# A change to a kernel

A Trainium2 kernel in Tile. Each change is traced through the code before it is run; then its result is given, and at the end why.

## The inputs

The reference program's inputs, by name, type and shape:

~~~text
x: float32 [4, 512, 512]
ctx_2048: float32 [4, 64, 512]
itok_Sx4_0_63: int32 [512, 4]
g_xattn: float32 [2]
g_ffn: float32 [2]
L0_xattn_desc_router: float32 [64, 512]
L0_xattn_W_q: float32 [512, 512]
L0_xattn_b_q: float32 [512]
L0_ffn_gate_w: float32 [32, 512]
L0_ffn_bias: float32 [32]
L0_ffn_w_gate: float32 [32, 256, 512]
L0_ffn_w_up: float32 [32, 256, 512]
L0_ffn_w_down: float32 [32, 512, 256]
L0_ffn_sg: float32 [256, 512]
L0_ffn_su: float32 [256, 512]
L0_ffn_sd: float32 [512, 256]
L1_ffn_router_w: float32 [8, 512]
L1_ffn_gate_w: float32 [8, 512, 352]
L1_ffn_up_w: float32 [8, 512, 352]
L1_ffn_down_w: float32 [8, 352, 512]
L1_ffn_s_gate_w: float32 [512, 704]
L1_ffn_s_gate_b: float32 [704]
L1_ffn_s_up_w: float32 [512, 704]
L1_ffn_s_up_b: float32 [704]
L1_ffn_s_down_w: float32 [704, 512]
L1_ffn_s_down_b: float32 [512]
~~~

## The kernel

This version passes the check below. Parts that the changes do not touch are left out, as marked.

~~~python
import math
from contextlib import ExitStack
import concourse.bass as bass
import concourse.tile as tile
from concourse import mybir
from concourse._compat import with_exitstack
from concourse.masks import make_identity
F32 = mybir.dt.float32
I32 = mybir.dt.int32
AF = mybir.ActivationFunctionType
ALU = mybir.AluOpType
AX = mybir.AxisListType
PSUM = bass.MemoryType.PSUM
DRAM = bass.MemoryType.DRAM
P = 128
B, S, D = 4, 512, 512
T = B * S
NT = T // P
TB = S // P
DC = D // P
N = 64
KSET = 4
HEADS = 16
HD = D // HEADS
# ... lines 25 to 27 left out
HC = CAP - P
NT2 = 3 * E0 // 2
NSLOT = E0 * CAP
E1, I1 = 8, 352
NT4 = (2 * T + E1 * (P - 1)) // P
NTS = 2 * T // P + E1 // 2
NCOL4 = E1 * T // P
NROW = 9
NYK = 7
NW = 3
WROW = 2 * DC * I1
GROUPS = [[TB * b + g for b in range(B)] for g in range(TB)]
EARLY = 2
PLACE = {t: (g, j) for g, ts in enumerate(GROUPS) for j, t in enumerate(ts)}
EPS = 1e-5
BIG = 3.0e38
SENT = -3.3e38
HIT = 3.3e38
EXP = [1.000000032258689, 0.4999999419164143, 0.16666430800008777, 0.041668004726484326,
       0.008374195651311374, 0.0013843606757282282]
ATANH = [2.0000000079251326, 0.6666631453227477, 0.4002491838338203, 0.2796046659571802,
# ... lines 49 to 58 left out
):
    nc = tc.nc
    V, A, G, PE = nc.vector, nc.scalar, nc.gpsimd, nc.tensor
    const = ctx.enter_context(tc.tile_pool(name="const", bufs=1))
    dram = ctx.enter_context(tc.tile_pool(name="dram", bufs=1, space=DRAM))
    sm = ctx.enter_context(tc.tile_pool(name="sm", bufs=2))
    work = ctx.enter_context(tc.tile_pool(name="work", bufs=2))
    ps_t = ctx.enter_context(tc.tile_pool(name="ps_t", bufs=2, space=PSUM))
    ps = ctx.enter_context(tc.tile_pool(name="ps", bufs=2, space=PSUM))
    h_dram = dram.tile([T, D + E0], F32, name="h_dram")
    y_dram = dram.tile([NSLOT + P, D], F32, name="y_dram")
    cnt_dram = dram.tile([(NT + 1) * E0, P], F32, name="cnt_dram")
    h4_dram = dram.tile([T, D], F32, name="h4_dram")
    slot_dram = dram.tile([E1 * T, 2], F32, name="slot_dram")
    y4_dram = dram.tile([2 * T, D], F32, name="y4_dram")
    xs = [const.tile([P, D], F32, name=f"x{t}") for t in range(NT)]
    lnT = [const.tile([P, DC, S], F32, name=f"lnT{g}") for g in range(B)]
    descT_sb = const.tile([P, DC, N], F32, name="descT_sb")
    nc.sync.dma_start(out=descT_sb, in_=descT)
    wq_sb = []
    for ec in range(DC):
        wq = work.tile([P, D], F32, name=f"wq{ec}", tag="row", bufs=NROW)
        nc.sync.dma_start(out=wq, in_=w_q[ec * P : (ec + 1) * P, :])
        wq_sb.append(wq)
    itok_sb = const.tile([P, TB, KSET], I32, name="itok_sb")
    nc.sync.dma_start(out=itok_sb, in_=itok.rearrange("(s p) k -> p s k", p=P))
    bq_sb = const.tile([P, DC], F32, name="bq_sb")
    nc.sync.dma_start(out=bq_sb, in_=b_q)
    gx = const.tile([P, 2], F32, name="gx")
    nc.sync.dma_start(out=gx, in_=g_xattn.partition_broadcast(P))
    gf = const.tile([P, 2], F32, name="gf")
    nc.sync.dma_start(out=gf, in_=g_ffn.partition_broadcast(P))
    ctx_sb = const.tile([P, B // 2, D], F32, name="ctx_sb")
    gate0_sb = const.tile([P, DC, E0], F32, name="gate0_sb")
    bias0_sb = const.tile([P, E0], F32, name="bias0_sb")
    gate1_sb = const.tile([P, DC, E1], F32, name="gate1_sb")
# ... lines 95 to 108 left out
    ident = const.tile([P, P], F32, name="ident")
    make_identity(nc, ident)
    ones = const.tile([P, P], F32, name="ones")
    V.memset(ones, 1.0)
    tri = const.tile([P, P], F32, name="tri")
# ... lines 114 to 117 left out
    inv_n = const.tile([P, P], F32, name="inv_n")
    V.memset(inv_n, 1.0 / N)
    tokid = const.tile([P, NT], I32, name="tokid")
    G.iota(tokid, pattern=[[P, NT]], base=0, channel_multiplier=1)
    tok1 = const.tile([P, NT], F32, name="tok1")
    G.tensor_scalar(tok1, tokid, 1.0, None, ALU.add)
    scope12 = ExitStack()
    sm12 = scope12.enter_context(tc.tile_pool(name="sm12", bufs=1))
    tri1 = sm12.tile([P, P], F32, name="tri1")
    G.tensor_tensor(tri1, tri, ident, ALU.add)
    ident2 = sm12.tile([P, N], F32, name="ident2")
    G.tensor_tensor(ident2, ident[:, :N], ident[:, N:], ALU.add)
    iota_i = sm12.tile([P, N], I32, name="iota_i")
    G.iota(iota_i, pattern=[[1, N]], base=0, channel_multiplier=0)
    iota_f = sm12.tile([P, N], F32, name="iota_f")
    G.tensor_copy(iota_f, iota_i)
    NQ = NT2 // 3
    slot_no = const.tile([P, NQ, 3], F32, name="slot_no")
# ... lines 136 to 140 left out
    odd = const.tile([P, NQ, 3], F32, name="odd")
# ... lines 142 to 144 left out
    expert_i = sm12.tile([P, NQ, 3], I32, name="expert_i")
    G.iota(expert_i, pattern=[[2, NQ], [0, 3]], base=0, channel_multiplier=0)
    expert = const.tile([P, NQ, 3], F32, name="expert")
    G.tensor_copy(expert, expert_i)
    G.tensor_tensor(expert, expert, odd, ALU.add)
    neg4e = const.tile([P, NQ, 3], F32, name="neg4e")
    G.tensor_scalar(neg4e, expert, -float(P // E0), None, ALU.mult)
    zrow_i = sm12.tile([P, NQ, 2], I32, name="zrow_i")
    G.iota(zrow_i, pattern=[[-3 * P, NQ], [-2 * P, 2]], base=NSLOT, channel_multiplier=1)
    zrow = sm12.tile([P, NQ, 2], F32, name="zrow")
    G.tensor_copy(zrow, zrow_i)
    back = sm12.tile([P, NQ, 2], F32, name="back")
    G.memset(back, 0.0)
    G.memset(back[:, :, 1], float(CAP))
    wbuf = [const.tile([P, WROW + 3 * D], F32, name=f"wbuf{w}") for w in range(NW)]
    def rsqrt_near(y, w, a):
        q = w[1]
        V.tensor_scalar(y.bitcast(I32), a.bitcast(I32), -0.5, 1597463007.0, ALU.mult, ALU.add)
        V.tensor_tensor(w[0], y, y, ALU.mult)
        V.tensor_tensor(w[0], w[0], a, ALU.mult)
        V.tensor_scalar(q, w[0], 0.375, -1.25, ALU.mult, ALU.add)
        V.tensor_tensor(q, q, w[0], ALU.mult)
        V.scalar_tensor_tensor(y, q, 1.875, y, ALU.add, ALU.mult)
    def rsqrt(a, n, tag):
        y = sm.tile([P, n], F32, name=f"rs_{tag}", tag=f"rs_{n}")
        w = sm.tile([P, 2, n], F32, name=f"rw_{tag}", tag=f"rw_{n}")
        rsqrt_near(y, (w[:, 0], w[:, 1]), a)
        w = w[:, 0]
        V.tensor_tensor(w, y, y, ALU.mult)
        V.scalar_tensor_tensor(w, w, -0.5, a, ALU.mult, ALU.mult)
        V.scalar_tensor_tensor(y, w, 1.5, y, ALU.add, ALU.mult)
        return y
    def exp_parts(e, c, m, q):
        magic = 12582912.0
        V.tensor_scalar(c, c, -87.0, None, ALU.max)
        V.tensor_scalar(m, c, 1.4426950408889634, magic, ALU.mult, ALU.add)
        V.tensor_scalar(m, m, magic, None, ALU.subtract)
        V.scalar_tensor_tensor(c, m, -0.693359375, c, ALU.mult, ALU.add)
        V.scalar_tensor_tensor(c, m, 2.12194440e-4, c, ALU.mult, ALU.add)
        V.tensor_scalar(q, c, EXP[-1], None, ALU.mult)
        for a in EXP[-2::-1]:
            V.scalar_tensor_tensor(q, q, a, c, ALU.add, ALU.mult)
        V.tensor_scalar(c.bitcast(I32), m, 127.0, 8388608.0, ALU.add, ALU.mult)
        V.scalar_tensor_tensor(e, q, 1.0, c, ALU.add, ALU.mult)
    def exp_neg(e, a, n, tag):
        m = sm.tile([P, n], F32, name=f"em_{tag}", tag=f"em_{tag}")
        q = sm.tile([P, n], F32, name=f"eq_{tag}", tag=f"eq_{tag}")
        exp_parts(e, a, m, q)
    def transposed(dst, src, name, part=slice(0, P)):
        pt = ps_t.tile([P, DC, P], F32, name=name, tag="pt")
        for c in range(DC):
            PE.transpose(pt[:, c, :], src[:, c * P : (c + 1) * P], ident)
        A.copy(dst, pt[:, :, part])
    def top_picks(s, k, width, v8, rep, mr):
        n = s.shape[1]
        for j in range(n):
            V.max(out=v8[:, j, :], in_=s[:, j, :width])
        V.tensor_copy(rep[:, :, :k], v8[:, :, :k])
        for j in range(n):
            V.match_replace(
                out=mr[:, j, :], in_to_replace=rep[:, j, :], in_values=s[:, j, :], imm_value=HIT
            )
    before = ExitStack()
    ENG = mybir.EngineType
    before.enter_context(tc.manual_schedule(engines={ENG.PE, ENG.DVE, ENG.Activation}))
    inv_sqrt_d = 1.0 / math.sqrt(D)
    NP = 2 * TB
    def tiles2(p):
        return [GROUPS[2 * p + a][k] for k in range(B) for a in range(2)]
    zero = work.tile([P, D], F32, name="zero", tag="row", bufs=NROW)
    G.memset(zero, 0.0)
    full = sm12.tile([E0, P], F32, name="full")
# ... lines 217 to 220 left out
    chain = sm12.tile([P, 7, NP * E0], F32, name="chain")
    flat = chain.rearrange("p a n -> p (a n)")
    itok_f = sm12.tile([P, TB, KSET], F32, name="itok_f")
    V.tensor_copy(itok_f, itok_sb)
    mask, bm = chain[:, 0, :].rearrange("p (g n) -> p g n", n=N), sm12.tile([P, TB, N], F32, name="bm")
# ... lines 226 to 232 left out
    pm = ps.tile([P, D], F32, name="pm", tag="g")
# ... lines 234 to 239 left out
    pb = ps.tile([1, N], F32, name="pb", tag="u")
# ... lines 241 to 244 left out
    msum = sm12.tile([P, 1], F32, name="msum")
    mrow = work.tile([P, D], F32, name="mrow", tag="sg")
# ... lines 247 to 249 left out
    bq_desc = sm12.tile([1, N], F32, name="bq_desc")
    V.tensor_copy(bq_desc, pb)
    pmt = ps.tile([P, DC + 1, N], F32, name="pmt", tag="u")
# ... lines 253 to 255 left out
    mT = sm12.tile([P, DC, N], F32, name="mT")
# ... lines 257 to 261 left out
    s1 = sm12.tile([P, NP, N + 6], F32, name="s1")
    G.memset(s1[:, :, N:], SENT)
    v1, rep1 = [sm12.tile([P, NP, 8], F32, name=n) for n in ("v1", "rep1")]
    G.memset(rep1, SENT)
    PARTS = [[0], [1], [2, 3]]
    stats1, scores1, wa1, gates1 = {}, {}, {}, {}
    def tiles1(u):
        return [t for g in PARTS[u] for t in GROUPS[g]]
    def look1(u):
        n = len(tiles1(u))
        s6 = sm12.tile([P, n, 6], F32, name=f"s61_{u}", tag="s61")
        mv = stats1[u] = sm12.tile([P, n, 2], F32, name=f"mv1_{u}", tag=f"mv1_{u}")
        for j, t in enumerate(tiles1(u)):
            V.bn_stats(s6[:, j, :], xs[t])
            V.bn_aggr(mv[:, j, :], s6[:, j, :])
    def score1(p):
        pss = ps.tile([P, S], F32, name=f"pss{p}", tag="g")
# ... lines 279 to 284 left out
        sT = work.tile([P, S], F32, name=f"sT{p}", tag="sg")
        A.copy(sT, pss)
        scores1[p] = ps_t.tile([P, B, 2 * N], F32, name=f"pst{p}", tag="pt")
        for k in range(B):
            PE.transpose(scores1[p][:, k, :], sT[:, k * P : (k + 1) * P], ident)
    def pick1(u):
        na = len(PARTS[u])
        n = B * na
        a = sm12.tile([P, 5, n], F32, name=f"a1_{u}", tag="a1", bufs=2)
# ... lines 294 to 314 left out
        wa = wa1[u] = sm12.tile([P, n, N], F32, name=f"wa{u}", tag=f"wa{n}")
# ... lines 316 to 319 left out
    norms2 = [sm12.tile([P, 5, NP], F32, name=f"n2_{p}") for p in range(2)]
    def mix1(u):
# ... lines 322 to 324 left out
        pw = ps_t.tile([P, na, 2, P], F32, name=f"pw{u}", tag="pt")
# ... lines 326 to 329 left out
        wT = work.tile([P, 2, 2, P], F32, name=f"wT{u}", tag="xnT", bufs=3)
        A.copy(wT[:, :na], pw)
        def sums(kk, a):
            for r in range(2):
                k = 2 * kk + r
                j, i = B * a + k, 2 * k + off + a
                t = tiles1(u)[j]
                po = ps.tile([P, D], F32, name=f"po1_{t}", tag="ou"[(kk * na + a) % 2])
                h = slice(r * N, (r + 1) * N)
                PE.matmul(po, lhsT=wT[h, a, kk, :], rhs=ctx_sb[h, kk, :], start=True, stop=True)
                V.scalar_tensor_tensor(
                    xs[t], po, gates1[u][:, j : j + 1], xs[t], ALU.mult, ALU.add, accum_out=a5[:, 4, i : i + 1]
                )
        def means(c):
            V.tensor_scalar(a5[:, 0, c], a5[:, 4, c], -1.0 / D, None, ALU.mult)
        def squares(i):
            t = tiles2(p)[i]
            sq = work.tile([P, S], F32, name=f"sq{t}", tag="sg")
            A.activation(sq, xs[t], AF.Square, bias=a5[:, 0, i : i + 1], accum_out=a5[:, 1, i : i + 1])
# ... lines 349 to 357 left out
    def cols(t):
        g, j = PLACE[t]
        return lnT[g][:, :, j * P : (j + 1) * P]
    def norm2(p):
        nm, ss, va, nb, _ = [norms2[p][:, j, :] for j in range(5)]
        V.tensor_scalar(va, ss, 1.0 / D, EPS, ALU.mult, ALU.add)
        rs = rsqrt(va, NP, f"b{p}")
        V.tensor_tensor(nb, nm, rs, ALU.mult)
        norms2[p] = rs, nb
    def turn2(p):
        rs, nb = norms2[p]
        for j, t in enumerate(tiles2(p)):
            h = work.tile([P, D], F32, name=f"h{t}", tag="row", bufs=NROW)
            V.tensor_scalar(h, xs[t], rs[:, j : j + 1], nb[:, j : j + 1], ALU.mult, ALU.add)
            nc.sync.dma_start(out=h_dram[t * P : (t + 1) * P, :D], in_=h)
            transposed(cols(t), h, f"pth{t}")
    lgs = {}
    def logits2(p):
        pl = ps.tile([P, S], F32, name=f"pl{p}", tag="u")
# ... lines 377 to 382 left out
        lT = work.tile([P, S], F32, name=f"lT{p}", tag="sg")
        A.copy(lT[: 2 * E0, :], pl[: 2 * E0, :])
        plt = ps_t.tile([P, B, 2 * E0], F32, name=f"plt{p}", tag="pt")
        for k in range(B):
            PE.transpose(plt[:, k, :], lT[: 2 * E0, k * P : (k + 1) * P], ident[: 2 * E0, : 2 * E0])
        lgs[p] = sm12.tile([P, NP * E0], F32, name=f"lg{p}", tag="lg", bufs=2)
        A.copy(lgs[p], plt.rearrange("p k e -> p (k e)"))
    s2 = sm12.tile([P, NP, E0 + 2], F32, name="s2")
    G.memset(s2[:, :, E0:], SENT)
    v2, rep2 = [sm12.tile([P, NP, 8], F32, name=n) for n in ("v2", "rep2")]
    G.memset(rep2, SENT)
    sel2 = sm12.tile([P, B, TB, E0], F32, name="sel2")
    rows2 = sm12.tile([P, B, TB, E0], F32, name="rows2")
    G.memset(rows2[:, :, 0, :], 0.0)
    def gate2(p):
        lg, (w, u, z, c, m, q, _) = lgs[p], [chain[:, j, :] for j in range(7)]
# ... lines 399 to 433 left out
        r = sm12.tile([P, NP], F32, name=f"r2_{p}", tag="r2")
# ... lines 435 to 437 left out
        wts = sm12.tile([P, B, 2, E0], F32, name=f"wts{p}", tag="wts")
# ... lines 439 to 444 left out
    def load_w0(w, wgu_d, wd_d):
        wgu = wbuf[w % NW][:, : 2 * DC * I0].rearrange("p (c i) -> p c i", c=DC)
        wd = wbuf[w % NW][:, 2 * DC * I0 :][:, : I0 // P * D].rearrange("p (c d) -> p c d", d=D)
        nc.sync.dma_start(out=wgu, in_=wgu_d)
        nc.sync.dma_start(out=wd, in_=wd_d)
        return wgu, wd
    lim = const.tile([P, 2], F32, name="lim")
# ... lines 452 to 455 left out
    def shared0(g, wgu, wd, early):
        it = work.tile([P, I0 // P, S], F32, name=f"it0s_{g}", tag="it")
        for ic in range(I0 // P):
            pg = ps.tile([P, S], F32, name=f"pg0s_{g}_{ic}", tag="g")
            pu = ps.tile([P, S], F32, name=f"pu0s_{g}_{ic}", tag="u")
# ... lines 461 to 466 left out
            sg = work.tile([P, 512], F32, name=f"sg0s_{g}_{ic}", tag="sg")
            A.activation(sg, pg, AF.Silu)
            if early:
                A.mul(it[:, ic, :], pu, gf[:, 0:1])
                G.tensor_tensor(it[:, ic, :], it[:, ic, :], sg, ALU.mult)
                G.tensor_scalar(it[:, ic, :], it[:, ic, :], lim[:, 0:1], lim[:, 1:2], ALU.min, ALU.max)
            else:
                V.scalar_tensor_tensor(it[:, ic, :], sg, gf[:, 0:1], pu, ALU.mult, ALU.mult)
                V.tensor_scalar(it[:, ic, :], it[:, ic, :], lim[:, 0:1], lim[:, 1:2], ALU.min, ALU.max)
            yield
        for j, t in enumerate(GROUPS[g]):
            po = ps.tile([P, D], F32, name=f"po0s_{t}", tag="o")
            if early:
                PE.matmul(po, lhsT=ident, rhs=xs[t], start=True, stop=False)
            for ic in range(I0 // P):
                PE.matmul(
                    po, lhsT=it[:, ic, j * P : (j + 1) * P], rhs=wd[:, ic, :],
                    start=(ic == 0 and not early), stop=(ic == I0 // P - 1),
                )
# ... lines 486 to 489 left out
            yield
    def run(steps):
        for _ in steps:
            pass
    ws0 = load_w0(0, wsgu0, wsd0)
    mix = [mix1(u) for u in range(len(PARTS))]
    score1(0)
    look1(0)
    run(pick1(0))
    look1(1)
    next(mix[0])
    next(mix[0])
    score1(1)
    run(pick1(1))
    look1(2)
    next(mix[1])
# ... lines 506 to 509 left out
    turn2(0)
    run(pick)
    logits2(0)
    for _ in range(2):
# ... lines 514 to 521 left out
    turn2(1)
    run(route0)
    logits2(1)
    run(early0)
    next(early1)
    next(early1)
    for _ in range(4):
        next(route1)
    upto = sm12.tile([P, B + 1, E0], F32, name="upto")
    G.memset(upto[:, 0, :], 0.0)
    row_sum = sm12.tile([P, B, E0], F32, name="row_sum")
# ... lines 533 to 536 left out
    ptot = ps.tile([P, NT, E0], F32, name="ptot", tag="g")
    prior = rows2.rearrange("p k j e -> p (k j) e")
    PE.matmul(ptot[:, : NT - 1, :], lhsT=ones, rhs=prior[:, 1:, :], start=True, stop=True)
    PE.matmul(ptot[:, NT - 1, :], lhsT=ones, rhs=upto[:, B, :], start=True, stop=True)
    run(route1)
    pcnt = ps.tile([P, B, P], F32, name="pcnt", tag="u")
    for k in range(B):
        PE.matmul(pcnt[:, k, :], lhsT=sel2[:, k, :, :], rhs=tri1, start=True, stop=False)
        PE.matmul(pcnt[:, k, :], lhsT=rows2[:, k, :, :], rhs=ones, start=False, stop=True)
    counts = work.tile([P, B, P], F32, name="counts", tag="row", bufs=NROW)
    A.copy(counts, pcnt)
    nc.sync.dma_start(out=cnt_dram[: NT * E0, :].rearrange("(k p) t -> p k t", p=P), in_=counts)
    ppos = ps.tile([P, NT, E0], F32, name="ppos", tag="o")
# ... lines 550 to 552 left out
    in_tile = sm12.tile([P, 2, E0], F32, name="in_tile")
# ... lines 554 to 556 left out
    lookf = sm12.tile([P, NQ, 3], F32, name="lookf")
# ... lines 558 to 561 left out
    look2 = const.tile([P, NT2], I32, name="look2")
    V.tensor_copy(look2, lookf.rearrange("p q r -> p (q r)"))
    tok2 = const.tile([P, NT2], F32, name="tok2")
# ... lines 565 to 569 left out
    get2 = const.tile([P, NT2], I32, name="get2")
    rows_of = const.tile([P, NT, 8], I32, name="rows_of")
# ... lines 572 to 583 left out
    V.tensor_tensor(key2, key2, kept2, ALU.mult)
    run(early1)
    before.close()
    by_hand = ExitStack()
# ... lines 588 to 590 left out
    def views4(w):
        wgu = wbuf[w % NW][:, :WROW].rearrange("p (a c i) -> p a c i", a=2, c=DC)
        return wgu, wbuf[w % NW][:, WROW:].rearrange("p (c d) -> p c d", d=D)
    chunks = [(0, P), (P, P), (2 * P, I1 - 2 * P)]
    def load_shared4(u, w):
        wgu, wd = views4(w)
        nc.sync.dma_start(out=wgu[:, 0], in_=wsg1[u])
        nc.sync.dma_start(out=wgu[:, 1], in_=wsu1[u])
        wd_d = wsd1[u]
        nc.sync.dma_start(out=wd[:, 0:2, :], in_=wd_d[0 : 2 * P, :].rearrange("(c p) d -> p c d", p=P))
        nc.sync.dma_start(out=wd[: I1 - 2 * P, 2, :], in_=wd_d[2 * P :, :])
        if u == 0:
            nc.sync.dma_start(out=wd[I1 - 2 * P : I1 - 2 * P + 1, 2, :], in_=sdb1[None, :])
    W4 = 2 + E0
    W5 = W4 + 1 + NTS
    weights, rows0, xbTs, sgs, its = {}, {}, {}, {}, {}
    def parts0(i):
        q, r = divmod(i, 3)
        if r == 1:
            return [(slice(0, HC), 2 * q), (slice(HC, P), 2 * q + 1)]
        return [(slice(0, P), 2 * q + r // 2)]
    def weights0(i):
        for _, e in parts0(i):
            if e not in weights:
                weights[e] = load_w0(1 + e, wgu0[e], wd0[e])
    FIND = [range(0, 2), range(2, 4)] + [range(i, i + 4) for i in range(4, NT2, 4)]
    found = {}
    def find0(k):
        found[k] = work.tile([P, 4, P], F32, name=f"found{k}", tag="xn")
        for j, i in enumerate(FIND[k]):
            G.indirect_dma_start(
                out=found[k][:, j, :],
                out_offset=None,
                in_=cnt_dram[:, :],
                in_offset=bass.IndirectOffsetOnAxis(ap=look2[:, i : i + 1], axis=0),
                bounds_check=(NT + 1) * E0 - 1,
                oob_is_err=False,
            )
            yield
    def count0(k):
        c, n, f = slice(FIND[k][0], FIND[k][-1] + 1), len(FIND[k]), found.pop(k)
        V.tensor_tensor(f[:, :n], f[:, :n], slots2[:, c, None].to_broadcast([P, n, P]), ALU.is_le)
        tok = tok2[:, c]
        ct = sm.tile([P, 4], F32, name=f"ct{k}", tag="ct")
        V.tensor_reduce(ct[:, :n], f[:, :n], AX.X, ALU.add)
        V.tensor_tensor(tok, tok, ct[:, :n], ALU.add)
        V.tensor_scalar(get2[:, c], tok, float(T - 1), None, ALU.min)
    def get0(i):
        rows0[i] = work.tile([P, D + E0], F32, name=f"xb{i}", tag="row", bufs=NROW)
        G.indirect_dma_start(
            out=rows0[i],
            out_offset=None,
            in_=h_dram[:, :],
            in_offset=bass.IndirectOffsetOnAxis(ap=get2[:, i : i + 1], axis=0),
            bounds_check=T - 1,
            oob_is_err=False,
        )
    def in0(i):
        xbTs[i] = work.tile([P, DC, P], F32, name=f"xbT{i}", tag="xnT", bufs=3)
        transposed(xbTs[i], rows0[i], f"ptb{i}")
    def up0(i):
        xbT, xb = xbTs.pop(i), rows0.pop(i)
        gu = ps.tile([P, 2 * I0], F32, name=f"gu{i}", tag="g")
# ... lines 654 to 659 left out
        sg = work.tile([P, 512], F32, name=f"sgb{i}", tag="sg")
# ... lines 661 to 666 left out
    def turn0(i):
        pt = ps.tile([P, I0 // P, P], F32, name=f"ptj{i}", tag="u")
        sg = sgs.pop(i)
        for ic in range(I0 // P):
            PE.transpose(pt[:, ic, :], sg[:, ic * P : (ic + 1) * P], ident)
        its[i] = work.tile([P, I0 // P, P], F32, name=f"itb{i}", tag="it")
        A.copy(its[i], pt)
    def down0(i):
        it = its.pop(i)
        po = ps.tile([P, D], F32, name=f"pob{i}", tag="o")
        for ic in range(I0 // P):
            for p_, e in parts0(i):
                PE.matmul(
                    po[p_, :], lhsT=it[:, ic, p_], rhs=weights[e][1][:, ic, :],
                    start=(ic == 0), stop=(ic == I0 // P - 1),
                )
        y = work.tile([P, D], F32, name=f"y{i}", tag="row", bufs=NROW)
        V.tensor_copy(y, po)
        return y
    def mean3(b):
        pmn = ps.tile([P, D], F32, name=f"pmn{b}", tag="o")
        h = slice(b % 2 * N, (b % 2 + 1) * N)
        PE.matmul(pmn, lhsT=inv_n[h, :], rhs=ctx_sb[h, b // 2, :], start=True, stop=True)
        for t in range(b * TB, (b + 1) * TB):
            n = N if t % TB == TB - 1 else P
            V.scalar_tensor_tensor(xs[t][:n, :], pmn[:n, :], gx[:n, 1:2], xs[t][:n, :], ALU.mult, ALU.add)
    for i in range(3):
        weights0(i)
    for k in range(2):
        run(find0(k))
    count0(0)
    get0(0)
# ... lines 699 to 701 left out
    get0(3)
    run(find0(2))
    k2 = sm12.tile([P, NT, 8], F32, name="k2")
    for t in range(NT):
# ... lines 706 to 735 left out
    c4 = ctx.enter_context(tc.tile_pool(name="c4", bufs=1))
    sm4 = ctx.enter_context(tc.tile_pool(name="sm4", bufs=2))
    TURN = [0, 1, 3, 2]
    T2 = 2 * TB
    s4, mr4 = [[c4.tile([P, T2, E1 + 6], F32, name=f"{n}_{i}") for i in range(2)] for n in ("s4", "mr4")]
    v84, rep4 = [[c4.tile([P, T2, 8], F32, name=f"{n}_{i}") for i in range(2)] for n in ("v84", "rep4")]
    sel4 = [c4.tile([P, T2, E1], F32, name=f"sel4_{i}") for i in range(2)]
# ... lines 743 to 745 left out
    prior4 = c4.tile([P, NT + 1, E1], F32, name="prior4")
    G.memset(prior4[:, 0, :], 0.0)
    base_i = c4.tile([P, E1], I32, name="base_i")
    G.iota(base_i, pattern=[[-T, E1]], base=E1 * T, channel_multiplier=0)
    base4 = c4.tile([P, E1], F32, name="base4")
    G.tensor_copy(base4, base_i)
    ent = c4.tile([P, NT, 2, 2], F32, name="ent")
    ent_i = c4.tile([P, NT, 2], I32, name="ent_i")
# ... lines 754 to 761 left out
    cmask = c4.tile([P, N], F32, name="cmask")
# ... lines 763 to 767 left out
    tile_i = c4.tile([P, NT4], I32, name="tile_i")
    G.iota(tile_i, pattern=[[1, NT4]], base=0, channel_multiplier=0)
    stats4 = [sm4.tile([P, TB, 2], F32, name=f"mv4_{g}", tag=f"mv4_{g}", bufs=1) for g in range(B)]
    def look4(t):
        g, j = PLACE[t]
        s6 = sm4.tile([P, 6], F32, name=f"s64_{t}", tag="s64")
        V.bn_stats(s6, xs[t])
        V.bn_aggr(stats4[g][:, j, :], s6)
    def sums4():
        todo = [(t, k) for g in TURN for t in GROUPS[g] for k in range(K0)]
        coming = {}
        def gather1(n):
            t, k = todo[n]
            coming[n] = c4.tile([P, D], F32, name=f"yk{t}_{k}", tag="yk", bufs=NYK)
            G.indirect_dma_start(
                out=coming[n],
                out_offset=None,
                in_=y_dram[:, :],
                in_offset=bass.IndirectOffsetOnAxis(ap=rows_of[:, t, k : k + 1], axis=0),
                bounds_check=NSLOT + P - 1,
                oob_is_err=False,
            )
# ... lines 790 to 799 left out
    def scales4(g, js, tag):
        mv, n = stats4[g][:, js], len(range(TB)[js])
        a = sm4.tile([P, 2, TB], F32, name=f"va4_{tag}", tag="va4", bufs=3)
        V.tensor_scalar(a[:, 0, :n], mv[:, :, 1], EPS, None, ALU.add)
        rs = rsqrt(a[:, 0, :n], n, f"ln4_{tag}")
        V.scalar_tensor_tensor(a[:, 1, :n], mv[:, :, 0], -1.0, rs, ALU.mult, ALU.mult)
        return rs, a[:, 1, :n]
    rows4n = {}
    def norm4(g):
        rs, nb = scales4(g, slice(0, TB), f"d{g}")
        for j, t in enumerate(GROUPS[g]):
            rows4n[t] = work.tile([P, D], F32, name=f"xn4_{t}", tag="row", bufs=NROW)
            A.activation(rows4n[t], xs[t], AF.Identity, bias=nb[:, j : j + 1], scale=rs[:, j : j + 1])
            A.dma_start(out=h4_dram[t * P : (t + 1) * P, :], in_=rows4n[t])
    def turn_in4(g):
        for t in GROUPS[g]:
            transposed(cols(t), rows4n.pop(t), f"pt4_{t}")
    def logits4(g):
        pl = ps.tile([P, TB, E1], F32, name=f"pl4_{g}", tag="u")
# ... lines 819 to 839 left out
    def places4(i):
        pos = ps.tile([P, T2, E1], F32, name=f"pos4_{i}", tag="u")
        PE.matmul(pos, lhsT=tri, rhs=sel4[i], start=True, stop=False)
        PE.matmul(pos, lhsT=ones, rhs=prior4[:, i * T2 : (i + 1) * T2, :], start=False, stop=True)
        return pos
    def route4(i, pos):
        s, v8, sel = s4[i], v84[i], sel4[i]
        key = sm4.tile([P, T2, E1], F32, name=f"key4_{i}", tag="key4", bufs=1)
# ... lines 848 to 851 left out
        k8 = sm4.tile([P, T2, 8], F32, name=f"k84_{i}", tag="k84", bufs=1)
        for j in range(T2):
            V.max(out=k8[:, j, :], in_=key[:, j, :])
        slot = sm4.tile([P, T2, 2], I32, name=f"slot4_{i}", tag="slot4")
        V.tensor_scalar(slot, k8[:, :, 0:2], -1.0, float(E1 * T), ALU.mult, ALU.add)
        p = sm4.tile([P, T2, E1], F32, name=f"p4_{i}", tag="p4", bufs=1)
        a = sm4.tile([P, T2, E1], F32, name=f"a4_{i}", tag="a4", bufs=1)
# ... lines 859 to 861 left out
        r = sm4.tile([P, T2], F32, name=f"r4_{i}", tag="r4")
# ... lines 863 to 866 left out
        tiles = [(g, j) for g in TURN[2 * i : 2 * i + 2] for j in range(TB)]
# ... lines 868 to 885 left out
    gb_sb = c4.tile([P, 2, 3], F32, name="gb_sb")
    ub_sb = c4.tile([P, 2, 3], F32, name="ub_sb")
    nc.sync.dma_start(out=gb_sb, in_=sgb1)
    nc.sync.dma_start(out=ub_sb, in_=sub1)
    def keys3(b):
        kb = c4.tile([P, DC, 4, N], F32, name=f"kb{b}", tag="kb", bufs=2)
        vb = c4.tile([P, HEADS // 2, 2, HD], F32, name=f"vb{b}", tag="vb", bufs=2)
        nc.sync.dma_start(out=kb, in_=kblk[b])
        nc.sync.dma_start(out=vb, in_=vblk[b])
        return kb, vb
# ... lines 896 to 898 left out
    cneg = c4.tile([P, N], F32, name="cneg")
    V.tensor_scalar(cneg, cmask, 1.0, 10000.0, ALU.subtract, ALU.mult)
    inv_sqrt_hd = 1.0 / math.sqrt(HD)
    def stage3(pair):
# ... lines 903 to 907 left out
        for j, t in enumerate(last):
            q = work.tile([P, D], F32, name=f"q{t}", tag="xn")
# ... lines 910 to 912 left out
        qT2 = work.tile([P, 2, DC, N], F32, name=f"qT{pair}", tag="xnT", bufs=3)
# ... lines 914 to 917 left out
        at = lnT[B - 1][:, 0:2, :].rearrange("p c (h k) -> p (c h) k", k=N)
        aT = lnT[B - 1][:, 2:4, :].rearrange("p c (r m) -> p (c r) m", m=P)
        pqs = []
        for half in range(2):
            pq = ps.tile([P, 8, N], F32, name=f"pq{pair}_{half}", tag="g")
# ... lines 923 to 937 left out
        mx = sm.tile([P, HEADS], F32, name=f"mx{pair}", tag="mx")
# ... lines 939 to 946 left out
        for half in range(2):
            pt = ps_t.tile([P, 4, P], F32, name=f"pta{pair}_{half}", tag="pt")
# ... lines 949 to 953 left out
        for j, b in enumerate(bs):
            pa = ps.tile([P, D], F32, name=f"pa{b}", tag="o")
# ... lines 956 to 965 left out
    def shared4(u, w, g):
        wgu, wd = views4(w)
        it = work.tile([P, 3, S], F32, name=f"it1_{u}_{g}", tag="it")
        extra = 1 if u == 0 else 0
        if extra:
            V.memset(it[I1 - 2 * P : I1 - 2 * P + 1, 2, :], 1.0)
        for ic, (i0, ni) in enumerate(chunks):
            pg = ps.tile([P, S], F32, name=f"pg1_{u}_{g}_{ic}", tag="g")
            pu = ps.tile([P, S], F32, name=f"pu1_{u}_{g}_{ic}", tag="u")
            for a, p_ in enumerate((pg, pu)):
                for c in range(DC):
                    PE.matmul(
                        p_[:ni, :], lhsT=wgu[:, a, c, i0 : i0 + ni], rhs=lnT[g][:, c, :],
                        start=(c == 0), stop=(c == DC - 1),
                    )
            yield
            sg = work.tile([P, S], F32, name=f"sg1_{u}_{g}_{ic}", tag="sg")
            A.activation(sg[:ni, :], pg[:ni, :], AF.Silu, bias=gb_sb[:ni, u, ic : ic + 1])
            V.scalar_tensor_tensor(
                it[:ni, ic, :], pu[:ni, :], ub_sb[:ni, u, ic : ic + 1], sg[:ni, :], ALU.add, ALU.mult
            )
            yield
        for j, t in enumerate(GROUPS[g]):
            po = ps.tile([P, D], F32, name=f"po1_{u}_{t}", tag="o")
            for ic, (_, ni) in enumerate(chunks):
                k = ni + (extra if ic == 2 else 0)
                PE.matmul(
                    po, lhsT=it[:k, ic, j * P : (j + 1) * P], rhs=wd[:k, ic, :],
                    start=(ic == 0), stop=(ic == 2),
                )
            V.scalar_tensor_tensor(xs[t], po, gf[:, 1:2], xs[t], ALU.mult, ALU.add)
            if u == 1:
                nc.sync.dma_start(out=out[t * P : (t + 1) * P, :], in_=xs[t])
            yield
    queue = ExitStack()
    queue.enter_context(tc.manual_schedule(engines={ENG.Pool}))
    d0, d1, d2, d3 = dense = [shared4(0, W4, g) for g in range(B)]
    att0, att1 = [stage3(pair) for pair in range(2)]
    late2, late3 = [shared0(g, *ws0, False) for g in (2, 3)]
    sums = sums4()
    def step(gen, n=1):
        for _ in range(n):
            next(gen)
    def more(n):
        step(sums, n)
    for late, ahead in ((late2, (3, 1, 1, 1, 1, 0)), (late3, (6, 2, 1, 1, 1, 2))):
        for n in ahead:
            step(late)
            more(n)
        if late is late2:
            more(8)
    norm4(0)
    turn_in4(0)
    more(7)
    step(d0)
    more(7)
    step(d0, 2)
    more(4)
    step(d0, 2)
    more(6)
    step(d0)
    more(4)
    step(d0)
    norm4(1)
    for n in (1, 1, 2):
        step(d0)
        more(n)
    take = logits4(0)
    turn_in4(1)
    step(d1)
    more(3)
    take()
    more(7)
    step(att0)
    step(d1, 2)
    more(5)
    step(att0)
    step(d1, 2)
    more(5)
    step(att0)
    step(d1)
    more(1)
    step(att0)
    step(d1, 2)
    step(att0)
    step(d1, 2)
    step(att0)
    more(3)
    step(att1)
    step(att0)
    take = logits4(1)
    step(att1)
    take()
    step(att1)
    more(2)
    pos = places4(0)
    step(att1)
    more(3)
    step(att1, 2)
    scatter0 = route4(0, pos)
    step(att1)
    for t in GROUPS[3]:
        look4(t)
    norm4(3)
    turn_in4(3)
    take = logits4(3)
    step(d3)
    more(7)
    take()
    step(d3, 2)
    more(7)
    step(d3, 2)
    for _ in sums:
        pass
    scatter0()
    step(d3)
    norm4(2)
    step(d3, 4)
    turn_in4(2)
    take = logits4(2)
    step(d2)
    take()
    pos = places4(1)
    step(d2, 2)
    route4(1, pos)()
    queue.close()
    total4 = ps.tile([P, E1], F32, name="total4", tag="u")
    PE.matmul(total4, lhsT=ones, rhs=prior4[:, NT, :], start=True, stop=True)
    plan = c4.tile([P, 2, E1], F32, name="plan")
    magic = 12582912.0
    ntl, first = plan[:, 0, :], plan[:, 1, :]
    V.tensor_scalar(ntl, total4, 1.0 / P, 0.5 - 1.0 / (2 * P), ALU.mult, ALU.add)
    V.tensor_scalar(ntl, ntl, magic, magic, ALU.add, ALU.subtract)
    V.memset(first, 0.0)
    for e in range(1, E1):
        V.tensor_tensor(first[:, e : e + 1], first[:, e - 1 : e], ntl[:, e - 1 : e], ALU.add)
    eid = c4.tile([P, NT4], F32, name="eid")
    same = c4.tile([P, NT4], F32, name="same")
    tile_f = c4.tile([P, NT4], F32, name="tile_f")
    tile_c = c4.tile([P, NT4], F32, name="tile_c")
    V.tensor_copy(tile_f, tile_i)
    V.tensor_copy(tile_c, tile_i)
    part_f = c4.tile([P, 1], F32, name="part_f")
    V.tensor_copy(part_f, tokid[:, 0:1])
    V.tensor_scalar(eid, tile_f, first[:, 1:2], None, ALU.is_ge)
    for e in range(2, E1):
        V.scalar_tensor_tensor(eid, tile_f, first[:, e : e + 1], eid, ALU.is_ge, ALU.add)
    used_f = c4.tile([P, 1], F32, name="used_f")
    V.tensor_tensor(used_f, first[:, E1 - 1 :], ntl[:, E1 - 1 :], ALU.add)
    used = c4.tile([P, 1], I32, name="used")
    V.tensor_copy(used, used_f)
    V.memset(same, 0.0)
    V.tensor_tensor(same[:, NW:NTS], eid[:, NW:NTS], eid[:, : NTS - NW], ALU.is_equal)
    V.tensor_scalar(eid, eid, float(P), part_f, ALU.mult, ALU.add)
    V.tensor_scalar(ntl, ntl, -1.0, float(T // P), ALU.mult, ALU.add)
    column, more = tile_f, c4.tile([P, NT4], F32, name="more")
    for e in range(1, E1):
        V.tensor_scalar(more, tile_c, first[:, e : e + 1], ntl[:, e - 1 : e], ALU.is_ge, ALU.mult)
        V.tensor_tensor(column, column, more, ALU.add)
    pick4 = c4.tile([P, NT4], F32, name="pick4")
    V.tensor_scalar(pick4, column, part_f, None, ALU.is_equal)
    step(d2)
    step(d2, 5)
    tab4 = c4.tile([P, P, 2], F32, name="tab4")
    nc.sync.dma_start(out=tab4, in_=slot_dram.rearrange("(c p) k -> c p k", p=P))
    pslot = ps.tile([P, 2, NT4], F32, name="pslot", tag="u")
    for k in range(2):
        PE.matmul(pslot[:, k, :], lhsT=tab4[:, :, k], rhs=pick4, start=True, stop=True)
    slots = c4.tile([P, 2, NT4], F32, name="slots")
    V.tensor_copy(slots, pslot)
    gat4 = c4.tile([P, NT4], I32, name="gat4")
    put4 = c4.tile([P, NT4], I32, name="put4")
    gatf, putf = column, pick4
    V.tensor_scalar(gatf, slots[:, 0, :], 1.0, 1.0, ALU.max, ALU.subtract)
    V.tensor_scalar(putf, gatf, float(T), -float(T), ALU.is_ge, ALU.mult)
    V.tensor_tensor(gat4, gatf, putf, ALU.add)
    V.tensor_scalar(putf, slots[:, 0, :], 0.0, float(4 * T), ALU.is_equal, ALU.mult)
    V.scalar_tensor_tensor(put4, slots[:, 0, :], -1.0, putf, ALU.add, ALU.add)
    wrow = c4.tile([P, NT4], I32, name="wrow")
    V.scalar_tensor_tensor(wrow, same, float(4 * E1 * P), eid, ALU.mult, ALU.add)
    run(d2)
    def gather(out_, src, idx, n):
        G.indirect_dma_start(
            out=out_,
            out_offset=None,
            in_=src[:, :],
            in_offset=bass.IndirectOffsetOnAxis(ap=idx, axis=0),
            bounds_check=n - 1,
            oob_is_err=False,
        )
    xrs, xrTs, sgs, its = {}, {}, {}, {}
    at4 = [W4 + 1 + i if i < NTS else W5 + 1 + (i - NTS) % 2 for i in range(NT4)]
    def weights4(i):
        wgu, wd = views4(at4[i])
        gather(wgu.rearrange("p a c i -> p (a c i)"), wgu1, wrow[:, i : i + 1], E1 * P)
        gather(wd.rearrange("p c d -> p (c d)"), wd1, wrow[:, i : i + 1], E1 * P)
    def rows4(i):
        xrs[i] = work.tile([P, D], F32, name=f"xr{i}", tag="row", bufs=NROW)
        gather(xrs[i], h4_dram, gat4[:, i : i + 1], T)
    def in4(i):
        xrTs[i] = work.tile([P, DC, P], F32, name=f"xrT{i}", tag="xnT", bufs=3)
        transposed(xrTs[i], xrs.pop(i), f"ptr{i}")
    def up4(i):
        (wgu, _), xbT = views4(at4[i]), xrTs.pop(i)
        pg = ps.tile([P, I1], F32, name=f"pgr{i}", tag="g")
        pu = ps.tile([P, I1], F32, name=f"pur{i}", tag="u")
        for a, p_ in enumerate((pg, pu)):
            for c in range(DC):
                PE.matmul(p_, lhsT=xbT[:, c, :], rhs=wgu[:, a, c, :], start=(c == 0), stop=(c == DC - 1))
        sg = work.tile([P, 512], F32, name=f"sgr{i}", tag="sg")
        A.activation(sg[:, :I1], pg, AF.Silu)
        V.scalar_tensor_tensor(sg[:, :I1], pu, slots[:, 1, i : i + 1], sg[:, :I1], ALU.mult, ALU.mult)
        sgs[i] = sg
    def turn4(i):
        pt = ps_t.tile([P, 3, P], F32, name=f"pti{i}", tag="pt")
        it = work.tile([P, 3, P], F32, name=f"itr{i}", tag="it")
        sg = sgs.pop(i)
        for ic, (i0, ni) in enumerate(chunks):
            PE.transpose(pt[:ni, ic, :], sg[:, i0 : i0 + ni], ident)
        A.copy(it[:, 0:2, :], pt[:, 0:2, :])
        A.copy(it[: I1 - 2 * P, 2, :], pt[: I1 - 2 * P, 2, :])
        its[i] = it
    def down4(i):
        (_, wd), it = views4(at4[i]), its.pop(i)
        po = ps.tile([P, D], F32, name=f"por{i}", tag="o")
        for ic, (i0, ni) in enumerate(chunks):
            PE.matmul(po, lhsT=it[:ni, ic, :], rhs=wd[:ni, ic, :], start=(ic == 0), stop=(ic == 2))
        yr = work.tile([P, D], F32, name=f"yr{i}", tag="row", bufs=NROW)
        V.tensor_copy(yr, po)
        d = G.indirect_dma_start(
            out=y4_dram[:, :],
            out_offset=bass.IndirectOffsetOnAxis(ap=put4[:, i : i + 1], axis=0),
            in_=yr,
            in_offset=None,
            bounds_check=2 * T - 1,
            oob_is_err=False,
        )
        tc.declare_no_dep(d.ins, group="y4", reason="rows are distinct")
        tc.add_to_no_dep_group("y4", d.ins)
    for i in range(4):
        rows4(i)
    for i in range(NW - 1):
        weights4(i)
    in4(0)
    up4(0)
    weights4(NW - 1)
    in4(1)
    turn4(0)
    for i in range(NTS):
        if i + 1 < NTS:
            up4(i + 1)
        if i + 2 < NTS:
            in4(i + 2)
        if i + 4 < NTS:
            rows4(i + 4)
        down4(i)
        if i + NW < NTS:
            weights4(i + NW)
        elif i + NW == NTS:
            load_shared4(1, W5)
        if i + 1 < NTS:
            turn4(i + 1)
    by_hand.close()
    with tc.If(nc.values_load(used[0:1, :], min_val=0, max_val=NT4) > NTS):
        for i in range(NTS, NT4):
            weights4(i)
            rows4(i)
            in4(i)
            up4(i)
            turn4(i)
            down4(i)
    for t in [t for ts in GROUPS for t in ts]:
        for k in range(2):
            yr = work.tile([P, D], F32, name=f"y4_{t}_{k}", tag="row", bufs=NROW)
            nc.sync.dma_start(out=yr, in_=y4_dram[k * T + t * P : k * T + (t + 1) * P, :])
            V.tensor_tensor(xs[t], xs[t], yr, ALU.add)
    for g in range(B):
        for _ in shared4(1, W5, g):
            pass
def _host_layout(i):
    import numpy as np
    def k_major(w):
        w = np.asarray(w)
        *lead, k, m = w.shape
        w = w.reshape(*lead, k // P, P, m)
        return np.ascontiguousarray(np.moveaxis(w, -3, -2))
    def t(w):
        return np.swapaxes(np.asarray(w), -1, -2)
    def halves(w):
        w = np.asarray(w)
        return np.moveaxis(w.reshape(w.shape[0], 2, I1), 1, 0)
    def beside(g, u):
        return np.concatenate([t(g), t(u)], axis=-1)
    def by_chunk(v):
        v = np.pad(np.asarray(v).reshape(2, I1), ((0, 0), (0, 3 * P - I1)))
        return np.ascontiguousarray(v.reshape(2, 3, P).transpose(2, 0, 1))
    c = np.ascontiguousarray
    ctxs = np.asarray(i["ctx_2048"])
    kblk = np.zeros((B, 4, HD, DC, 4, N), ctxs.dtype)
    vblk = np.zeros((B, 2, N, HEADS // 2, 2, HD), ctxs.dtype)
    for j in range(4):
        kblk[:, j, :, :, j] = ctxs.reshape(B, N, DC, 4, HD)[:, :, :, j].transpose(0, 3, 2, 1)
    for j in range(2):
        vblk[:, j, :, :, j] = ctxs.reshape(B, N, HEADS // 2, 2, HD)[:, :, :, j]
    kblk = kblk.reshape(B, P, DC, 4, N)
    vblk = vblk.reshape(B, P, HEADS // 2, 2, HD)
    return {
        "x": c(np.asarray(i["x"]).reshape(T, D)),
        "xT": c(np.asarray(i["x"]).reshape(B, TB, P, DC, P).transpose(1, 4, 3, 0, 2).reshape(B, P, DC, S)),
        "ctx": c(ctxs),
        "kblk": c(kblk),
        "vblk": c(vblk),
        "itok": c(np.asarray(i["itok_Sx4_0_63"])),
        "g_xattn": c(np.asarray(i["g_xattn"])),
        "g_ffn": c(np.asarray(i["g_ffn"])),
        "descT": k_major(t(i["L0_xattn_desc_router"])),
        "w_q": c(np.asarray(i["L0_xattn_W_q"])),
        "b_q": c(np.asarray(i["L0_xattn_b_q"]).reshape(DC, P).T),
        "gate0T": k_major(t(i["L0_ffn_gate_w"])),
        "bias0": c(np.asarray(i["L0_ffn_bias"])),
        "wgu0": k_major(beside(i["L0_ffn_w_gate"], i["L0_ffn_w_up"])),
        "wd0": k_major(t(i["L0_ffn_w_down"])),
        "wsgu0": k_major(beside(i["L0_ffn_sg"], i["L0_ffn_su"])),
        "wsd0": k_major(t(i["L0_ffn_sd"])),
        "gate1T": k_major(t(i["L1_ffn_router_w"])),
        "wgu1": c(
            np.stack([k_major(i["L1_ffn_gate_w"]), k_major(i["L1_ffn_up_w"])], axis=2).reshape(E1 * P, WROW)
        ),
        "wd1": k_major(
            np.pad(np.asarray(i["L1_ffn_down_w"]), ((0, 0), (0, 3 * P - I1), (0, 0)))
        ).reshape(E1 * P, 3 * D),
        "wsg1": k_major(halves(i["L1_ffn_s_gate_w"])),
        "wsu1": k_major(halves(i["L1_ffn_s_up_w"])),
        "wsd1": c(np.asarray(i["L1_ffn_s_down_w"]).reshape(2, I1, D)),
        "sgb1": by_chunk(i["L1_ffn_s_gate_b"]),
        "sub1": by_chunk(i["L1_ffn_s_up_b"]),
        "sdb1": c(np.asarray(i["L1_ffn_s_down_b"])),
    }
def kernel(**inputs):
    import concourse.bacc as _bacc
    from concourse.bass_utils import run_bass_kernel_spmd as _run
    nc = _bacc.Bacc("TRN2", target_bir_lowering=False, num_devices=1)
    arrays, args = {}, []
    for name, a in _host_layout(inputs).items():
        arrays[f"in_{name}_dram"] = a
        args.append(
            nc.dram_tensor(f"in_{name}_dram", a.shape, mybir.dt.from_np(a.dtype), kind="ExternalInput").ap()
        )
    args.append(nc.dram_tensor("out_0_dram", (T, D), F32, kind="ExternalOutput").ap())
    with tile.TileContext(nc) as tc:
        flamingo_gated(tc, *args)
    r = _run(nc, [arrays], core_ids=[0])
    return r.results[0]["out_0_dram"].reshape(B, S, D)
~~~

## The check

Each version is built for the chip and then run in the instruction-level simulator with its race detector on. The run must end, and the outputs must be finite and agree with the reference within bounds. A version can fail by a data race, a semaphore race, a deadlock, NaN or inf, wrong values, a read of memory that it has not written, or a refusal by the build. The simulator fills memory that was never written with NaN and refuses most reads of bytes that still belong to an earlier tile. Tile gives a tile its slot at its first write; tiles of one tag take their slots in the order in which the code first writes them, while other ready work may be reordered; a deadlock over slots is found when the kernel is built.

## Change 1, to the kernel above

~~~diff
--- before.py
+++ after.py
@@ -1202,6 +1202,7 @@
         )
         tc.declare_no_dep(d.ins, group="y4", reason="rows are distinct")
         tc.add_to_no_dep_group("y4", d.ins)
+    after = [shared4(1, W5, g) for g in range(B)]
     for i in range(4):
         rows4(i)
     for i in range(NW - 1):
@@ -1218,6 +1219,8 @@
             in4(i + 2)
         if i + 4 < NTS:
             rows4(i + 4)
+        if i + 1 == NTS:
+            step(after[0])
         down4(i)
         if i + NW < NTS:
             weights4(i + NW)
@@ -1225,6 +1228,7 @@
             load_shared4(1, W5)
         if i + 1 < NTS:
             turn4(i + 1)
+    step(after[0], 2)
     by_hand.close()
     with tc.If(nc.values_load(used[0:1, :], min_val=0, max_val=NT4) > NTS):
         for i in range(NTS, NT4):
@@ -1239,9 +1243,8 @@
             yr = work.tile([P, D], F32, name=f"y4_{t}_{k}", tag="row", bufs=NROW)
             nc.sync.dma_start(out=yr, in_=y4_dram[k * T + t * P : k * T + (t + 1) * P, :])
             V.tensor_tensor(xs[t], xs[t], yr, ALU.add)
-    for g in range(B):
-        for _ in shared4(1, W5, g):
-            pass
+    for steps in after:
+        run(steps)
 def _host_layout(i):
     import numpy as np
     def k_major(w):
~~~

### Trace

1. The diff, hunk by hunk.
   - `after = [shared4(1, W5, g) for g in range(B)]`: four generators are created, with no instruction yet.
   - `if i + 1 == NTS: step(after[0])` before `down4(i)`: PE matmuls into one tile each of PSUM tags "g" and "u", reading `wbuf[W5 % NW]` and `lnT[0]`.
   - `step(after[0], 2)` before `by_hand.close()`: Silu into "sg", a Vector write into an "it" tile, and the next "g"/"u" matmuls.
   - Tail: `for steps in after: run(steps)` replaces the fresh generators.

2. Names. `step` is still the function defined by `def step(gen, n=1)`. `more` has been rebound to a tile, but `step` does not use it. `shared4` keeps its `it` local, and the later `its` and `sgs` dictionaries are not touched. Calling each generator once keeps tile names such as `it1_1_0` unique.

3. Are the weights present at the first step? T = 2048 gives NTS = 32 + 4 = 36 and NT4 = (4096 + 1016) // 128 = 39. `W5 = W4 + 1 + NTS` is W4+37, congruent to W4+1 modulo 3. Routed tile i uses W4+1+i, so i = 0, 3, ..., 33 share that buffer. At i = 32, `weights4(35)` fills the buffer congruent to W4+36. At i = 33, `i + NW == NTS` holds and `load_shared4(1, W5)` follows `down4(33)`. The first step comes at i = 35, so its reads are traced after those DMA writes. The generator's `views4` also runs only at that point. Closed.

4. Could that load and the PE queue wait on each other? The load waits for `up4(33)` and `down4(33)`, both already issued on PE at i = 32 and 33. The new matmuls wait for the load, and nothing before the load needs them. No cycle.

5. PSUM slots. `up4(35)` is issued at i = 34 with its Silu and its Vector read, which free its "g" and "u" slots. At i = 35 the ic = 0 tiles take a slot each. `down4(35)` uses "o". Then the ic = 0 tiles are read and the ic = 1 pair is written, with two slots per tag available. The tiles are 512 fp32, one bank each. Tags "g", "u" and "o" at two slots plus "pt" at two make eight banks, unchanged.

6. SBUF slots. `it` is first written in the second step, by `scalar_tensor_tensor` into `it[:ni, 0, :]`. The "it" tag has two slots. its[34] was read by `down4(34)` and its[35] by `down4(35)`, whose matmuls are issued before that write. The shape [P, 3, S] was already used under this tag, so there is no growth. For "sg", the `sg` of `up4(35)` was consumed by `turn4(35)` at i = 34.

7. What stays live across `tc.If`? The third step ends at the yield after the ic = 1 matmuls, so one "g" slot, one "u" slot and one "it" slot remain held. No "sg" slot does. Does the block starve? It runs i = 36, 37, 38 as `up4`, `turn4`, `down4` in sequence. up4(36) takes the free "g" and "u" slots, which its Silu and Vector read release before up4(37). turn4(36) takes the free "it" slot, and down4(36) releases it before turn4(37). Slots come from a free pool, so the held slot need not rotate. Nothing inside the block waits for code after it.

8. Can the block damage the held data? `at4` gives 36 → W5+1, 37 → W5+2, 38 → W5+1, none of them congruent to W5. The held PSUM tiles sit in their own banks. The Trainium skill's PSUM page confines a start matmul's clearing to the bank holding its output, and the ic = 1 group has already stopped anyway. `lnT[0]` has no writer in `in4`, `up4` or the rest of the block.

9. Early arithmetic against `xs`. The three advanced steps write only pg, pu, sg and `it[:, 0]`. The update `xs[t] += po * gf` and the output DMA come after all three chunks, inside `run(after[0])`, which follows the y4 additions. For u = 1, `extra` is 0 and the row counts are 128, 128 and 96, so each row of `it` that is read has been written.

10. The resumed generator. Silu reads the ic = 1 `pg`, Vector writes `it[:, 1]`, and ic = 2 takes the other "g"/"u" slots. Groups 1 to 3 start afterwards, with "it" slots freeing in order. Operand kinds match the earlier `shared4` calls: PE writes PSUM, and Vector takes one PSUM tensor plus one SBUF tensor.

11. The lines that open `by_hand` are left out. In code order on PE, Vector and Scalar the order above is acyclic, and dependencies cover any other order.

12. Weighing. No fault was found. The riskiest new access is the read after the conditional of the ic = 1 `pg`/`pu` written before it. It closes on the second slot per tag and on the release order of `up4` and `down4` inside the block. What remains is how the builder treats rotating tiles held over a conditional. The forecast is a pass.

Verdict before the run: it passes the check (chance of passing: 80 in 100).

### Result

The version deadlocked.

~~~text
DeadlockException: Deadlock detected!
Tile pgr36_6382 (needed by I-6364, BassTileConditionalBlock from kernel.py::1233) is waiting for a slot of tag 'g' of pool 'ps' (bufs=2); only 1 of that tag's slots is held (by pg1_1_0_1_6339), but this control-flow block can't start until as many are free as its body uses.
If the tiles on a line above must be live at the same time, raise bufs= for their tag or give some of them another tag.
  line 1318, in kernel: with tile.TileContext(nc) as tc:
~~~

## Trying a fix

The message says the conditional at kernel.py::1233 cannot start until as many "g" slots are free as its body uses. The body calls `up4` for 36, 37 and 38, and a need of both slots of bufs=2 fits the message; `pg1_1_0_1` holds one. `step(after[0])` and `step(after[0], 2)` stop the generator after its ic = 1 matmuls, before their readers, so that tile spans the block. So does `pu1_1_0_1` in "u", and the group's `it`, whose tag `turn4` writes three times. The repair here is to leave no slot of "g", "u" or "it" held at the block. One further step reads the ic = 1 pair. The finished chunks must survive, so for u = 1 they move to tag "yk", of the same [P, 512] size and idle after `sums4`; stopping one step earlier would still hold `it`.

~~~diff
--- before.py
+++ after.py
@@ -966,9 +966,14 @@
     def shared4(u, w, g):
         wgu, wd = views4(w)
-        it = work.tile([P, 3, S], F32, name=f"it1_{u}_{g}", tag="it")
+        it = []
+        if u == 0:
+            whole = work.tile([P, 3, S], F32, name=f"it1_{u}_{g}", tag="it")
+            it = [whole[:, c, :] for c in range(3)]
         extra = 1 if u == 0 else 0
         if extra:
-            V.memset(it[I1 - 2 * P : I1 - 2 * P + 1, 2, :], 1.0)
+            V.memset(it[2][I1 - 2 * P : I1 - 2 * P + 1, :], 1.0)
         for ic, (i0, ni) in enumerate(chunks):
+            if u == 1:
+                it.append(c4.tile([P, S], F32, name=f"it1_{u}_{g}_{ic}", tag="yk", bufs=NYK))
             pg = ps.tile([P, S], F32, name=f"pg1_{u}_{g}_{ic}", tag="g")
             pu = ps.tile([P, S], F32, name=f"pu1_{u}_{g}_{ic}", tag="u")
@@ -983,5 +988,5 @@
             A.activation(sg[:ni, :], pg[:ni, :], AF.Silu, bias=gb_sb[:ni, u, ic : ic + 1])
             V.scalar_tensor_tensor(
-                it[:ni, ic, :], pu[:ni, :], ub_sb[:ni, u, ic : ic + 1], sg[:ni, :], ALU.add, ALU.mult
+                it[ic][:ni, :], pu[:ni, :], ub_sb[:ni, u, ic : ic + 1], sg[:ni, :], ALU.add, ALU.mult
             )
             yield
@@ -991,5 +996,5 @@
                 k = ni + (extra if ic == 2 else 0)
                 PE.matmul(
-                    po, lhsT=it[:k, ic, j * P : (j + 1) * P], rhs=wd[:k, ic, :],
+                    po, lhsT=it[ic][:k, j * P : (j + 1) * P], rhs=wd[:k, ic, :],
                     start=(ic == 0), stop=(ic == 2),
                 )
@@ -1229,5 +1234,5 @@
         if i + 1 < NTS:
             turn4(i + 1)
-    step(after[0], 2)
+    step(after[0], 3)
     by_hand.close()
     with tc.If(nc.values_load(used[0:1, :], min_val=0, max_val=NT4) > NTS):
~~~

Four steps in all now finish chunks 0 and 1, so "g", "u" and "sg" are free at the conditional. Two of the seven "yk" slots stay held, and the body uses none of them. Later groups take three each, and six fit. Both shapes are 2 KiB per partition, so the pool does not grow. The risk left is a use of "yk" in a left-out line or another limit on tiles live over the block; both look small. Chance of passing: 88 in 100.

The patched version passed the check.

The run confirms that the patched version builds, ends and agrees with the reference; it was not run on a chip. The patch cures the fault and gives up nothing of the change: chunks 0 and 1 of group 0 still start early. The extra step and the move to "yk" were not tested apart. That "yk" is idle after `sums4` rests in part on left-out lines. A tag of its own for `it` might also do, for more SBUF.

## Why change 1 failed

What decides the case is the rule for entry to a control-flow block, which comes from the message: the slots of a tag that the body has still to take must be free before it starts. Before the change, every `shared4(1, W5, g)` was created and run after `tc.If`. The tiles taken earlier under the body's tags had their readers before the block, so nothing that came after it held it up.

On a chip. The build stops while the instructions are being ordered, so no program exists and nothing reaches a chip.

The trace in hindsight. Step 7 went wrong. It saw that one "g", one "u" and one "it" slot stay held across `tc.If`, then ran the body's tiles one by one, as if the body drew and returned slots like straight-line code. The block is scheduled as a discrete unit, so the slots its body has still to take must be free at its entry. Its line "Nothing inside the block waits for code after it" looked inside the block, while the block's own start was what waited.

Step 12 named the right access and closed it with the same false argument. Step 11's claim that the order is acyclic fails once the block's start is counted as a waiter. Step 4's check for a cycle holds but covers only the weight load. The slot and tile counts in steps 3, 5, 6 and 8 are right.

To carry over. When a change carries a tile live across a `tc.If`, compare, for each tag the body also uses, the slots free at the block's entry, plus any that the body's own tiles already hold, with the number the whole body uses, up to `bufs`, not with its peak when run in sequence. The limit at `bufs` is inferred: the body writes three "g" tiles over two slots, and the message says only that one free slot was too few.
